# A change to a kernel

A Trainium2 kernel in raw Bass. Each change is traced through the code before it is run; then its result is given, and at the end why.

## The inputs

The reference program's inputs, by name, type and shape:

~~~text
x: float32 [32, 64, 128]
ctx_1024: float32 [32, 64, 128]
L0_xattn_Wq: float32 [128, 128]
L0_xattn_bq: float32 [128]
L0_xattn_Wk: float32 [128, 128]
L0_xattn_bk: float32 [128]
L0_xattn_Wv: float32 [128, 128]
L0_xattn_bv: float32 [128]
L0_xattn_Wo: float32 [128, 128]
L0_xattn_bo: float32 [128]
L0_ffn_w_gate: float32 [128, 8]
L0_ffn_w_g: float32 [8, 128, 176]
L0_ffn_w_u: float32 [8, 128, 176]
L0_ffn_w_d: float32 [8, 176, 128]
L1_xattn_Wq: float32 [128, 128]
L1_xattn_bq: float32 [128]
L1_xattn_Wk: float32 [128, 128]
L1_xattn_bk: float32 [128]
L1_xattn_Wv: float32 [128, 128]
L1_xattn_bv: float32 [128]
L1_xattn_Wo: float32 [128, 128]
L1_xattn_bo: float32 [128]
L1_ffn_gate_w: float32 [128, 8]
L1_ffn_W1: float32 [8, 128, 512]
L1_ffn_b1: float32 [8, 512]
L1_ffn_W2: float32 [8, 512, 128]
L1_ffn_b2: float32 [8, 128]
~~~

## The kernel

This version passes the check below. Parts that the changes do not touch are left out, as marked.

~~~python
import itertools
from contextlib import ExitStack
import numpy as np
import concourse.bass as bass
from concourse import mybir
F32 = mybir.dt.float32
F16 = mybir.dt.float16
BF16 = mybir.dt.bfloat16
U32 = mybir.dt.uint32
ALU = mybir.AluOpType
ACT = mybir.ActivationFunctionType
AX = mybir.AxisListType
P = 128
SEQ = 64
PER_TILE = P // SEQ
D = 128
HEADS = 16
HD = D // HEADS
PAIRS = HEADS // 2
# ... lines 20 to 22 left out
VW = HD + 1
EXPERTS = 8
# ... lines 25 to 32 left out
G = 4
EPS = 1e-5
WSCALE = 1024.0
ASCALE = 16.0
ROW = D + 4
SLOTS = 2048
ST = 256
EARLY = 12
MT0 = 5
MT1 = 18
MT = MT0 + MT1
# ... lines 44 to 50 stand in the diff
    if not isinstance(value, int) or value > 0:
        eng.wait_ge(sem, value)
def build(nc, a, out):
    tokens = a["x"].shape[0] * a["x"].shape[1]
    TILES = tokens // P
    GROUPS = TILES // G
    GT = G * P
    with ExitStack() as ctx:
        def sb(name, shape, dt):
            return ctx.enter_context(nc.sbuf_tensor(name, shape, dt))
        def sems(names, suffix=""):
            return {n: ctx.enter_context(nc.semaphore(n + suffix)) for n in names.split()}
# ... lines 63 to 72 left out
        ident = sb("ident", [P, P], F32)
        ident16 = sb("ident16", [P, P], F16)
        iota8 = sb("iota8", [P, EXPERTS], F32)
# ... lines 76 to 81 stand in the diff
        N_B1 = EXPERTS * STEPS1
        bias16 = sb("bias16", [P, 6], F32)
        bv_cols = sb("bv_cols", [P, 2, 2, 64], F16)
        bias_sum = sb("bias_sum", [33, 2, P], F32)
        bias_raw = sb("bias_raw", [33, 2, P], F32)
        bias_hi = sb("bias_hi", [33, 2, P], F16)
        bias_rows = sb("bias_rows", [P, 2, P], F16)
        wq32 = sb("wq32", [P, 2, P], F32)
        wo32 = sb("wo32", [P, 2, P], F32)
        identb = sb("identb", [P, P], BF16)
        minus_ones = sb("minus_ones", [P, HALF], BF16)
        gate_raw = sb("gate_raw", [P, 2, EXPERTS], F32)
        gate_w = sb("gate_w", [P, 2, 2, EXPERTS], F16)
        b2_rows = sb("b2_rows", [P, EXPERTS, D], F16)
        before16 = sb("before16", [P, P], F16)
        every16 = sb("every16", [P, P], F16)
# ... lines 98 to 111 left out
        vals_flat = sb("vals", [P, 2 * TILES * PER_TILE * PAIRS * 2 * VW], F16)
        vals = vals_flat[:, :].rearrange("p (i t b a h v) -> p i t b a h v", i=2, t=TILES, b=PER_TILE, a=PAIRS, h=2)
# ... lines 114 to 116 left out
        rows32 = w0_words[:, 0:TILES * ROW].rearrange("p (t r) -> p t r", r=ROW)
# ... lines 118 to 144 left out
        probs = carve([2, HEADS * SEQ], F32)
        pT = carve([2, 2, PAIRS, P], F16)
        p_f = carve([2, 4 * P], F32)
        mx = carve([2, HEADS], F32)
        m_cols = carve([2, P], BF16)
        m_T = carve([2, P], BF16)
        rden = carve([2, HEADS], F32)
        o_n = carve([2, P], F32)
        oT = carve([2, P], F32)
# ... lines 154 to 180 left out
        chosen16 = carve([TILES, EXPERTS], F16)
        ranked = carve([4, EXPERTS], F32)
        picked = carve([4, 2, EXPERTS], F32)
        place = carve([TILES, 2], F32).bitcast(U32)
# ... lines 185 to 187 left out
        done = carve([EXPERTS + 1], F32)
# ... lines 189 to 197 left out
        xT_now = fx[:, 0, 0:2 * P].rearrange("p (n k) -> p n k", n=2)
        xs_T = fx[:, 1, :].bitcast(F16).rearrange("p (m i k) -> p m i k", m=2, i=2)
        hid1 = area[:, 2048:6144].bitcast(F16).rearrange("p (n i k) -> p n i k", n=8, i=2)
        ys = [part[:, n, :, :] for part in (area[:, 6144:7168].rearrange("p (n h d) -> p n h d", n=4, h=2),
                                            fx[:, 2:4, :].rearrange("p g (m h d) -> p (g m) h d", m=2, h=2)) for n in range(4)]
        ps = ctx.enter_context(nc.psum_tensor("ps", [P, 8, 512], F32))
        half_bank = [ps[:, b, :].bitcast(F16) for b in range(8)]
        m_bank = ps[:, 7, 2 * P:2 * P + P // 2].bitcast(BF16)
        PARTS = ((0, 4), (4, 8), (8, 12), (12, 15), (15, 16))
        part_bank = (0, 1, 2, 3, 5)
        POOL_ROWS = 15
# ... lines 209 to 215 stand in the diff
        LD = [F[1][f"ld{n}"] for n in range(LOADS)]
        SO = [F[1][f"so{n}"] for n in range(OUTS)]
        SUM = [F[1][f"sum{n}"] for n in range(GROUPS)]
        sorted_rows = nc.dram_tensor("sorted_rows", (EXPERTS * SLOTS + ST, ROW), U32).ap()
# ... lines 220 to 230 left out
        c_dram = a["ctx_1024"].rearrange("b s d -> (b s) d").rearrange("(t p) d -> p t d", p=P)
        out_dram = out.rearrange("b s d -> (b s) d").rearrange("(t p) d -> p t d", p=P)
# ... lines 233 to 238 stand in the diff
            return part_chosen(t - 1)
        def row_slot(l, g):
            return g if l else g % 2
        def value_parts(j, h2):
            rows = slice(64 * h2, 64 * h2 + 64)
            f = ps[rows, 4 + j % 2, :].rearrange("p (s a h v) -> p s a h v", s=4, h=2, v=HD)[:, :, :, h2, :]
            hi, lo = (vals[rows, c, 2 * j:2 * j + 2, :, :, h2, 0:HD].rearrange("p t b a v -> p (t b) a v") for c in range(2))
# ... lines 246 to 248 left out
        def _(sp):
            sp.dma_start(ident[:, :], a["ident"]).then_inc(s["ids"], 16)
# ... lines 251 to 259 left out
            def place_keys(l, part):
# ... lines 261 to 265 left out
                for n in range(QUADS):
                    for j in range(QUAD):
                        rows = slice(32 * n + HD * j, 32 * n + HD * j + HD)
# ... lines 269 to 333 left out
        def _(act):
# ... lines 335 to 367 left out
            def attention(l):
                q = A
                def step(t):
# ... lines 371 to 374 left out
                    if alive(t + 1):
                        act.wait_ge(q["p_ps"], 2 * T + 3)
                        positive_wait(act, q["o_ps"], T)
                        nc.scalar.activation(pT[:, (t + 1) % 2, 0, 0:4, :], ps[:, 4, :].rearrange("p (a b) -> p a b", a=4),
                                             ACT.Copy).then_inc(q["p_hi"], 1)
                    if alive(t + 2):
                        act.wait_ge(q["mt_ps"], T + 3)
                        positive_wait(act, q["fold"], 2 * T + 2)
                        nc.scalar.activation(m_T[:, t % 2, :], m_bank, ACT.Copy).then_inc(q["mt"], 1)
                    if alive(t + 1):
                        act.wait_ge(q["p_ps"], 2 * T + 4)
                        nc.scalar.activation(pT[:, (t + 1) % 2, 0, 4:8, :], ps[:, 5, :].rearrange("p (a b) -> p a b", a=4),
                                             ACT.Copy).then_inc(q["p_hi"], 1)
# ... lines 388 to 394 stand in the diff
                        for h in range(2):
                            act.wait_ge(q["fold"], 2 * T + 5 + h)
# ... lines 397 to 403 stand in the diff
                        rows_normalise(t - 2)
                    if l == 0 and t in PIECE_STEPS:
# ... lines 406 to 411 left out
                for t in range(-3, TILES + 1):
                    step(t)
            def rows_normalise(j):
                act.wait_ge(F[1]["nm"], j + 1)
                nc.scalar.activation(rows32[:, j, 0:D], x[:, j, :], ACT.Identity, bias=shift[:, j:j + 1], scale=rstd[:, j:j + 1]).then_inc(F[1]["xh"], 1)
# ... lines 417 to 421 left out
            def routing_high(q, p):
                t0, t1 = PARTS[p]
                act.wait_ge(q["xt_ps"], p + 1)
                nc.scalar.activation(xTa[:, 0, t0 * P:t1 * P], ps[:, part_bank[p], 0:(t1 - t0) * P], ACT.Copy).then_inc(q["xt_hi"], 1)
            def sort_rows():
                q = F[1]
                for t in range(TILES + 1, TILES + 4):
                    if alive(t - 2):
                        rows_normalise(t - 2)
                    if alive(t - 3):
                        turned_rows(t - 3)
                act.wait_ge(q["pr"], 1)
                nc.scalar.activation(prob[:, :, 1], diff, ACT.Exp).then_inc(q["ex"], 1)
                nc.scalar.activation(act_warm[:, 1:2], minus_half[:, :], ACT.Gelu)
# ... lines 436 to 557 left out
        def _(pool):
# ... lines 559 to 580 left out
            def attention(l):
                q = A
                def step(t):
                    T = TILES * l + t
                    if l == 1 and alive(t - 2):
                        j = t - 2
                        pool.wait_ge(s["ag"], j + 3 * TILES + 1)
                        nc.gpsimd.tensor_tensor(rstd[:, j:j + 1], mv[:, j, 1:2], minus_half[:, 0:1], ALU.pow).then_inc(s["rs"], 1)
                    if l == 0 and alive(t - 2):
                        j = t - 2
                        rstds(j, 1, j + TILES, j % 2)
                        if j < POOL_ROWS:
                            pool.wait_ge(s["rs"], j + (2 * l + 1) * TILES + 1)
                            nc.gpsimd.tensor_scalar(rows_now[j // G][:, j % G * P:(j % G + 1) * P], x[:, j, :], mv[:, j, 0:1], rstd[:, j:j + 1],
                                                    ALU.subtract, ALU.mult).then_inc(F[l]["xh"], 1)
                    if alive(t + 3):
                        v = (t + 3) % 2
                        pool.wait_ge(q["mx"], 2 * T + 8)
                        positive_wait(pool, q["mt_ps"], T + 2)
                        m4 = mx[:, v, :].rearrange("p (n j) -> p n j", n=QUADS)
                        m_hi, m_lo = (m_cols[:, v, :].rearrange("p (n c j) -> p n c j", n=QUADS, j=QUAD)[:, :, c, :] for c in range(2))
# ... lines 602 to 627 stand in the diff
                nc.gpsimd.tensor_tensor(b2_rows[32:33, :, :], b2_raw[32:33, :, :], b2_hi[32:33, :, :], ALU.subtract).then_inc(s["b2"], 1)
                pool.wait_ge(s["b2"], 35)
# ... lines 630 to 637 left out
            for n in range(N0):
                pool.wait_ge(q["hi"], n + 1)
                nc.gpsimd.tensor_tensor(hid[:, n % 4, 1, :], gated[:, n % 4, :], hid[:, n % 4, 0, :],
                                        ALU.subtract).then_inc(q["lo"], 1)
# ... lines 642 to 648 left out
                row_normalise(1, t)
            pool.wait_ge(s["init"], 16 * (5 + FILLS + 1))
# ... lines 651 to 658 stand in the diff
                for h in range(2):
                    nc.gpsimd.indirect_dma_start(out=expert_sums, out_offset=bass.IndirectOffsetOnAxis(ap=to_row[:, j, h:h + 1], axis=0),
                                                 in_=ys[j % OUTS][:, h, :], in_offset=None).then_inc(SO[j % OUTS], 16)
        @block.vector
        def _(dve):
# ... lines 664 to 671 left out
            nc.vector.memset(bias_rows[:, :, :], 0.0).then_inc(s["ones"], 1)
# ... lines 673 to 735 left out
            def attention(l):
                q = A
                inv = 1 / ASCALE ** 2
                hh = HEADS // 2
                def statistics(t):
                    dve.wait_ge(q["res"], TILES * l + t + 1)
                    positive_wait(dve, s["agg"], t + ((2 * l + 1) * TILES - 1))
                    spread(t, t % 2)
                    dve.wait_ge(s["st"], t + (2 * l + 1) * TILES + 1)
                    positive_wait(dve, s["ag"], t + ((2 * l + 1) * TILES - 1))
                    if l == 1:
                        positive_wait(dve, F[1]["nm"], t - 1)
                    mean_var(t % 2)
                    if l == 1:
                        dve.wait_ge(s["agg"], t + 3 * TILES + 1)
                        nc.vector.tensor_scalar(mv[:, t, 1:2], mv_now[:, t % 2, 1:2], EPS, None, ALU.add).then_inc(s["ag"], 1)
                def row_shift(t):
# ... lines 753 to 761 stand in the diff
                    if l == 0 and t == -1:
                        output_bias()
# ... lines 764 to 789 stand in the diff
                        low(F[l], 0)
                    if l == 0 and t == TILES - 2:
# ... lines 792 to 796 left out
                    if alive(t + 3):
                        v = (t + 3) % 2
                        dve.wait_ge(q["s_ps"], T + 4)
                        positive_wait(dve, q["ml"], T + 2)
                        for h in range(2):
# ... lines 802 to 822 stand in the diff
                if i is not None:
                    choose(i)
# ... lines 825 to 836 stand in the diff
                r, n = slice(t0, t1), t1 - t0
                c = 320 + EXPERTS * (t0 % 4)
                dve.wait_ge(q["lg_ps"], t1)
                nc.vector.tensor_copy(logits[:, r, :], ps[:, 7, c:c + n * EXPERTS].rearrange("p (t e) -> p t e", e=EXPERTS)).then_inc(q["lg"], 1)
                dve.wait_ge(q["lg"], i + 1)
                for t in range(t0, t1):
                    nc.vector.max(top_v[:, t, :], logits[:, t, :]).then_inc(q["top"], 1)
                for t in range(t0, t1):
                    dve.wait_ge(q["top"], t + 1)
                    nc.vector.max_index(top_i[:, t, :], top_v[:, t, :], logits[:, t, :]).then_inc(q["idx"], 1)
                dve.wait_ge(q["idx"], t1)
                nc.vector.tensor_copy(rows32[:, r, D:D + 2], top_i[:, r, 0:2]).then_inc(q["rk"], 1)
                dve.wait_ge(q["rk"], next(rank_steps))
                nc.vector.tensor_tensor(pick[:, r, :, :], iota8[:, :].unsqueeze(1).unsqueeze(1).broadcast_to([P, n, 2, EXPERTS]),
                                        rows32[:, r, D:D + 2].unsqueeze(3).broadcast_to([P, n, 2, EXPERTS]), ALU.is_equal).then_inc(q["rk"], 1)
                dve.wait_ge(q["rk"], next(rank_steps))
                nc.vector.tensor_tensor(chosen16[:, r, :], pick[:, r, 0, :], pick[:, r, 1, :], ALU.add).then_inc(q["a16"], 1)
            def locate(i):
                q = F[1]
                t0, t1 = SORT_PARTS[i]
                r, n = slice(t0, t1), t1 - t0
                dve.wait_ge(q["rk_ps"], i + 1)
                base = first_row if i == 0 else bases[:, i % 2, :]
                nc.vector.tensor_tensor(ranked[:, 0:n, :], ps[:, 7, 352:352 + n * EXPERTS].rearrange("p (t e) -> p t e", e=EXPERTS),
                                        base.unsqueeze(1).broadcast_to([P, n, EXPERTS]), ALU.add).then_inc(q["rk"], 1)
                nc.vector.tensor_tensor(bases[:, (i + 1) % 2, :], ps[:, 7, 384:392], base, ALU.add).then_inc(q["bs"], 1)
                dve.wait_ge(q["rk"], next(rank_steps))
                nc.vector.tensor_tensor(picked[:, 0:n, :, :], pick[:, r, :, :], ranked[:, 0:n, :].unsqueeze(2).broadcast_to([P, n, 2, EXPERTS]),
                                        ALU.mult).then_inc(q["rk"], 1)
                dve.wait_ge(q["rk"], next(rank_steps))
                with nc.allow_low_precision(reason="row numbers, whole and below 2 ** 15"):
                    nc.vector.tensor_reduce(place[:, r, :], picked[:, 0:n, :, :], axis=AX.X, op=ALU.add).then_inc(q["place"], 1)
                dve.wait_ge(q["place"], i + 1)
# ... lines 870 to 877 stand in the diff
                q = F[1]
                dve.wait_ge(q["ex"], 1)
                nc.vector.tensor_scalar(diff, prob[:, :, 1], 1.0, None, ALU.add).then_inc(q["pr"], 1)
                dve.wait_ge(q["pr"], 2)
                nc.vector.reciprocal(prob[:, :, 0], diff).then_inc(q["pr"], 1)
                dve.wait_ge(q["pr"], 3)
                nc.vector.tensor_tensor(prob[:, :, 1], prob[:, :, 1], prob[:, :, 0], ALU.mult).then_inc(q["pr"], 1)
            over_e = lambda ap, n: ap.unsqueeze(1).broadcast_to([P, n, EXPERTS])
            over_t = lambda ap, n: ap.unsqueeze(2).broadcast_to([P, n, EXPERTS])
            def whole_tiles():
                q = F[1]
                nc.vector.tensor_tensor(spans, counts.unsqueeze(2).broadcast_to([P, EXPERTS, 8]),
                                        multiples.unsqueeze(1).broadcast_to([P, EXPERTS, 8]), ALU.is_gt).then_inc(q["rk"], 1)
# ... lines 891 to 919 left out
            def early_counts():
                q = F[1]
                nc.vector.scalar_tensor_tensor(counts, bases[:, 0, :], 1.0 - ST, first_row, ALU.add, ALU.subtract).then_inc(q["rk"], 1)
                dve.wait_ge(q["rk"], next(rank_steps))
                nc.vector.memset(done[:, EXPERTS:EXPERTS + 1], 0.0).then_inc(q["rk"], 1)
                dve.wait_ge(q["rk"], next(rank_steps))
                whole_tiles()
            def early_tiles():
                q = F[1]
                last_tiles(tiles_of)
                nc.vector.tensor_tensor(begin, ends, tiles_of, ALU.subtract).then_inc(q["rk"], 1)
                dve.wait_ge(q["rk"], next(rank_steps))
                tile_experts(0, MT0)
            def early_rows():
                q = F[1]
                tile_rows(0, MT0, tiles_of)
                nc.vector.tensor_scalar(begin, begin, float(MT0), None, ALU.min).then_inc(q["rk"], 1)
                dve.wait_ge(q["rk"], next(rank_steps))
                nc.vector.scalar_tensor_tensor(done[:, 0:EXPERTS], ends, float(MT0), begin, ALU.min, ALU.subtract).then_inc(q["rk"], 1)
                dve.wait_ge(q["rk"], next(rank_steps))
                nc.vector.tensor_tensor(done_step, done[:, 1:EXPERTS + 1], done[:, 0:EXPERTS], ALU.subtract).then_inc(q["rk"], 1)
                dve.wait_ge(q["rk"], next(rank_steps))
                nc.vector.tensor_scalar(first_done, done[:, 0:1], float(ST), None, ALU.mult).then_inc(q["rk"], 1)
                dve.wait_ge(q["rk"], next(rank_steps))
# ... lines 944 to 1089 left out
                        nc.vector.scalar_tensor_tensor(x[:, t, :], sums[:, 0, t, :], prob[:, t, 0:1], x[:, t, :], ALU.mult, ALU.add).then_inc(q["add"], 1)
# ... lines 1091 to 1094 left out
                        nc.vector.tensor_tensor(x[:, t0:t0 + 2, :], x[:, t0:t0 + 2, :], sums[:, 1, t0:t0 + 2, :], ALU.add).then_inc(q["add"], 1)
# ... lines 1096 to 1104 left out
            for g in range(GROUPS):
# ... lines 1106 to 1114 left out
                if g == 2:
                    dve.wait_ge(s["ld_s"], 16 * (1 + 4 + 2 + 1))
# ... lines 1117 to 1122 stand in the diff
            keys_low(1, 0)
            keys_low(1, 1)
# ... lines 1125 to 1133 left out
            sort_rows()
            experts1()
        @block.tensor
        def _(pe):
            def three(dst, lhs, rhs, start=True, stop=True, **kw):
                pe.matmul(dst, lhs[0], rhs[0], start=start, stop=False, **kw)
                pe.matmul(dst, lhs[0], rhs[1], start=False, stop=False, **kw)
                return pe.matmul(dst, lhs[1], rhs[0], start=False, stop=stop, **kw)
            pe.wait_ge(s["ids"], 16)
            def transpose_weights(l):
                pe.wait_ge((s["ld_w0"], s["ld_w1"])[l], 16 * 4)
                for n in range(4):
                    mm = pe.transpose(ps[:, 6, n * P:(n + 1) * P], w_raw[:, 4 * l + n, :], ident[:, :])
# ... lines 1147 to 1150 left out
            def transpose_context(g):
                pe.wait_ge((s["ld_c0"], s["ld_c1"], s["ld_c2"], s["ld_c3"])[g], 16)
                positive_wait(pe, s["ct_lo"], g - 1)
                for n in range(G):
                    mm = pe.transpose(ps[:, g % 2, n * P:(n + 1) * P], ctx_raw[:, G * g + n, :], ident[:, :])
# ... lines 1156 to 1164 left out
            def project_values(l, j):
# ... lines 1166 to 1169 left out
                for n in range(4):
                    c = [ctx_T[:, i, (4 * j + n) * SEQ:(4 * j + n + 1) * SEQ] for i in range(2)]
                    for ci, wi in ((0, 0), (0, 1), (1, 0)):
                        for h2 in range(2):
                            mm = pe.matmul(ps[64 * h2:64 * h2 + 64, 4 + j % 2, n * P:(n + 1) * P], c[ci], wv[wi],
                                           start=(ci + wi == 0), stop=(ci == 1))
                mm.then_inc(KV["v_ps"], 1)
            def turn_queries(l, g):
# ... lines 1178 to 1180 left out
                for k in range(G):
                    mm = pe.transpose(ps[:, 6, k * P:(k + 1) * P], fx[:, row_slot(l, g), k * P:(k + 1) * P], ident[:, :])
# ... lines 1183 to 1188 left out
            def output_bias():
                pe.wait_ge(s["wt_lo"], 2)
                pe.wait_ge(s["bv"], 4)
                for l in range(2):
                    mm = three(ps[0:64, 6, l * P:(l + 1) * P], (bv_cols[:, l, 0, :], bv_cols[:, l, 1, :]), W(l, "o"))
                mm.then_inc(s["bo_ps"], 1)
            def attention(l):
                q = A
# ... lines 1197 to 1214 stand in the diff
                        bank7_read(t)
                    if alive(t + 2):
                        pe.wait_ge(q["ml"], T + 3)
                        positive_wait(pe, q["mt"], T + 2)
                        positive_wait(pe, q["res"], min(T - 1, TILES * (l + 1)))
                        pe.transpose(m_bank, m_cols[:, t % 2, :], identb[:, :]).then_inc(q["mt_ps"], 1)
                    if alive(t + 3):
# ... lines 1222 to 1226 left out
                        positive_wait(pe, q["ex"], 2 * T + 4)
                        scores(t + 3, v, 0).then_inc(q["s_half"], 1)
                    if alive(t - 1):
                        pe.wait_ge(q["on"], 2 * T)
                        if l == 1 and alive(t - 3):
# ... lines 1232 to 1238 stand in the diff
                        for h in range(2):
                            r = slice(64 * h, 64 * h + 64)
                            pe.matmul(ps[:, 2 * v + h, :], m_T[r, v, :], minus_ones[r, :], start=False, stop=True,
                                      skip_group_check=True).then_inc(q["fold"], 1)
# ... lines 1243 to 1250 left out
                    if l == 0 and t == TILES:
                        part_logits(l, 2)
# ... lines 1253 to 1258 stand in the diff
                    if alive(t - 1):
# ... lines 1260 to 1282 stand in the diff
                        rows = slice(32 * n, 32 * n + 32)
                        qi, ki = ((0, 0), (0, 1), (1, 0))[i]
                        for b in range(PER_TILE):
                            tok = slice(P * t + SEQ * b, P * t + SEQ * b + SEQ)
# ... lines 1287 to 1294 stand in the diff
                if part_ranked(t - 1) is not None:
                    pe.wait_ge(F[1]["bs"], part_ranked(t - 1) + 1)
            def turn_row(j):
                q = F[1]
                pe.wait_ge(q["xh"], j + 1)
# ... lines 1300 to 1330 stand in the diff
                if p < 2:
                    pe.wait_ge(A["ex"], 2 * TILES * l + 2 * (TILES - 1))
                elif p < 4:
                    pe.wait_ge(A["ex"], 2 * TILES * (l + 1))
                else:
                    pe.wait_ge(A["p_f"], TILES * (l + 1))
                for t in range(t0, t1):
                    if t < POOL_ROWS:
                        pe.wait_ge(q["xh"], t + 1)
                    else:
                        pe.wait_ge(q["xd"], t - POOL_ROWS + 1)
                    mm = pe.transpose(ps[:, part_bank[p], (t - t0) * P:(t - t0 + 1) * P], rows_now[t // G][:, t % G * P:(t % G + 1) * P], ident[:, :])
                mm.then_inc(q["xt_ps"], 1)
            def part_logits(l, p):
                q = F[l]
                t0, t1 = PARTS[p]
                pe.wait_ge(s["small_lo"], 1)
                pe.wait_ge(q["xt_lo"], p + 1)
                for t in range(t0, t1):
                    r = slice(t * P, (t + 1) * P)
                    mm = three(ps[:, part_bank[p], (t - t0) * EXPERTS:(t - t0 + 1) * EXPERTS], (xTa[:, 0, r], xTa[:, 1, r]),
                               (gate_w[:, l, 0, :], gate_w[:, l, 1, :]))
                mm.then_inc(q["lg_ps"], 1)
            def routing(l):
# ... lines 1355 to 1364 left out
                for t in range(TILES):
                    c = (t % 8) * P
                    mm = pe.transpose(half_bank[6 + t // 8][:, c:c + P], comb16[:, t, :], ident16[:, :])
                    if t % 8 == 7:
                        mm.then_inc(q["ct_ps"], 1)
            def down(dst, h, w, first, last):
                for t in range(G):
                    r = slice(t * P, (t + 1) * P)
                    mm = three(dst[:, r], (h[:, 0, r], h[:, 1, r]), w, start=first and t == 0, stop=last, skip_group_check=True)
                return mm
            def place0(n):
                i, k = divmod(n, K0)
                f = slice((k % STEPS0) * P, (k % STEPS0 + 1) * P)
                tok = slice(1024 * i + GT * (k // STEPS0), 1024 * i + GT * (k // STEPS0) + GT)
# ... lines 1379 to 1407 left out
            def experts1():
# ... lines 1409 to 1433 left out
                def down(j, e):
# ... lines 1435 to 1440 left out
                    for f in range(STEPS1):
# ... lines 1442 to 1445 left out
                        for h in range(2):
                            r = slice((2 * (f % 2) + h) * P, (2 * (f % 2) + h + 1) * P)
                            mm = three(dst[h], (hid1[:, n % 8, 0, r], hid1[:, n % 8, 1, r]), w,
# ... lines 1449 to 1488 left out
            pe.wait_ge(F[0]["res"], GROUPS)
            turn_queries(1, 0)
            for g in range(GROUPS):
                project_values(1, VALUES_AT[g][0])
                if g == 0:
                    pe.wait_ge(F[0]["res"], GROUPS + 1)
                project_queries(1, g)
                for j in VALUES_AT[g][1:]:
                    project_values(1, j)
# ... lines 1498 to 1504 stand in the diff
    for r in (HI_ROW, LO_ROW):
        rows[r + np.arange(HID0) // M0, np.arange(HID0)] = 1
# ... lines 1507 to 1521 left out
    earlier = (lane < np.arange(P)[None, :]).astype(np.float16)
# ... lines 1523 to 1539 left out
~~~

## The check

Each version is built for the chip and then run in the instruction-level simulator with its race detector on. The run must end, and the outputs must be finite and agree with the reference within bounds. A version can fail by a data race, a semaphore race, a deadlock, NaN or inf, wrong values, a read of memory that it has not written, or a refusal by the build. The simulator fills memory that was never written with NaN and refuses most reads of bytes that still belong to an earlier tile. The race detector takes semaphore waits and drains, with what follows from them, as order. Queue order serves between TensorE's matmuls and transposes, except in the row-tile case below; on another engine it does not order a compute instruction's write after an earlier compute instruction's read, whatever the distance. It also counts as data races, when nothing orders them, two engines on one PSUM bank and 32-partition quadrant, reads included; two matmuls from different row tiles of one tiling mode into one bank and quadrant; and two Pool instructions in which different Q7 cores both read or both write the same 16 partitions, the cores being counted from each operand's start partition. A wait on an engine's compute instruction covers its earlier compute instructions. Most reads of SBUF or PSUM bytes last written under another tensor's name are refused, padding included.

## Change 1, to the kernel above

~~~diff
--- before.py
+++ after.py
@@ -44,7 +44,10 @@
 LOADS = 4
 OUTS = 8
 FILLS = 16
-SORT_PARTS = ((0, 4), (4, 8), (8, 10), (10, EARLY), (EARLY, 14), (14, 15), (15, 16))
+SORT_PARTS = ((0, 4), (4, 8), (8, 10), (10, EARLY), (EARLY, 16))
+SUB_FROM = 8
+LAST = 14
+STORED = {8: 2, 9: 4, 10: 6, 11: 8, 12: 11, 13: 13, 14: 16, 15: 18, 16: 19}
 TABLE = 192
 HI_ROW, LO_ROW = 0, 32
 def positive_wait(eng, sem, value):
@@ -76,6 +79,7 @@
         expert_rows = sb("expert_rows", [P, HID0], F16)
         two_rows = sb("two_rows", [P, P], F16)
         w_raw = sb("w_raw", [P, 8, P], F32)
+        minus_ident16 = w_raw[:, 0, 0:P // 2].bitcast(F16)
         wT = sb("wT", [P, 2, 8, P], F16)
         col_raw = sb("col_raw", [P, P], F32)
         cols = sb("cols", [P, P], F32)
@@ -209,7 +213,7 @@
         s = sems("ld_x0 ld_x1 ld_x2 ld_x3 ld_c0 ld_c1 ld_c2 ld_c3 ld_w0 ld_w1 ld_k ld_s col_ps cols ids ones wt_ps wt_hi wt_lo ct_ps ct_hi ct_lo "
                  "small_hi small_lo zero st agg ag rs out_d ch0_in ch_in0 ch_in1 ch_hi ch_lo init bv bo_ps bo b2")
         KV = sems("k_ps k_hi k_lo v_ps v_hi v_lo kd0 kd1 xh xt_ps xt q_ps q_hi q_lo", "_kv")
-        A = sems("s_half s_ps mx mh ml mt_ps mt fold ex p_ps p_hi p_f p_lo p_lop o_ps rd on ot_ps ot y_ps res", "_a")
+        A = sems("s_half s_ps mx mh ml mt_ps mt fold ex p_ps p_hi p_sub p_f p_lo p_lop o_ps rd on ot_ps ot y_ps res", "_a")
         F = [sems("xh xt_ps xt_hi lg_ps lg top idx ex pr up act hi lo down "
                   + ("gu xd xt_lo oh cb c16 ct_ps ct_a ct_d res t1 gt", "sa a16 rk_ps rk bs place tbl b1_ps b1 slots_ps xs_hi xs_lo gate y "
                      "tok nm wq sc ld0 ld1 ld2 ld3 so0 so1 so2 so3 so4 so5 so6 so7 sum0 sum1 sum2 sum3 add")[l], f"_f{l}") for l in range(2)]
@@ -233,6 +237,12 @@
         W_NAMES = [f"L{l}_xattn_W{n}" for l in range(2) for n in "qkvo"]
         def alive(t):
             return not isinstance(t, int) or 0 <= t < TILES
+        def turned_by_pe(l, t):
+            return l == 1 and t >= SUB_FROM
+        def out_bank(l, t):
+            return (0, 1)[t - LAST] if l == 1 and t >= LAST else 6
+        def y_bank(l, t):
+            return (2, 3)[t - LAST] if l == 1 and t >= LAST else 7
         def part_chosen(t):
             return next((p for p, (t0, t1) in enumerate(SORT_PARTS) if t == t1 + 2), None)
         def part_ranked(t):
@@ -388,7 +398,7 @@
                     if alive(t - 1):
                         act.wait_ge(q["ot_ps"], T)
                         positive_wait(act, q["y_ps"], T - 2)
-                        nc.scalar.activation(oT[:, (t - 1) % 2, :], ps[:, 7, 0:P], ACT.Copy).then_inc(q["ot"], 1)
+                        nc.scalar.activation(oT[:, (t - 1) % 2, :], ps[:, y_bank(l, t - 1), 0:P], ACT.Copy).then_inc(q["ot"], 1)
                     if l == 1 and alive(t - 3):
                         turned_rows(t - 3)
                     if alive(t + 2):
@@ -397,7 +407,11 @@
                             positive_wait(act, q["p_ps"], 2 * T + 1 + h)
                             nc.scalar.activation(probs[:, t % 2, h * HALF:(h + 1) * HALF], ps[:, 2 * (t % 2) + h, :], ACT.Exp,
                                                  scale=float(HD) ** -0.5 / ASCALE ** 2).then_inc(q["ex"], 1)
-                    if alive(t + 1):
+                    if alive(t + 1) and turned_by_pe(l, t + 1):
+                        act.wait_ge(q["p_sub"], t + 2 - SUB_FROM)
+                        nc.scalar.activation(pT[:, (t + 1) % 2, 1, 4:8, :], ps[:, 5, :].rearrange("p (a b) -> p a b", a=4),
+                                             ACT.Copy).then_inc(q["p_f"], 1)
+                    elif alive(t + 1):
                         positive_wait(act, q["p_lop"], T)
                         nc.scalar.activation(p_f[:, (t + 1) % 2, :], ps[:, 5, :], ACT.Copy).then_inc(q["p_f"], 1)
                     if l == 1 and alive(t - 2):
@@ -602,26 +616,27 @@
                         nc.gpsimd.tensor_copy(m_hi, m4).then_inc(q["mh"], 1)
                         pool.wait_ge(q["mh"], T + 4)
                         nc.gpsimd.tensor_tensor(m_lo, m4, m_hi, ALU.subtract).then_inc(q["ml"], 1)
-                    if alive(t + 1):
+                    if alive(t + 1) and not turned_by_pe(l, t + 1):
                         pool.wait_ge(q["p_f"], T + 2)
                         pool.wait_ge(q["p_hi"], 2 * T + 4)
                         positive_wait(pool, q["o_ps"], T)
                         nc.gpsimd.tensor_tensor(pT[:, (t + 1) % 2, 1, 4:8, :].rearrange("p a b -> p (a b)"), p_f[:, (t + 1) % 2, :],
                                                 pT[:, (t + 1) % 2, 0, 4:8, :].rearrange("p a b -> p (a b)"), ALU.subtract).then_inc(q["p_lop"], 1)
-                    if l == 1 and TILES // 2 <= t <= TILES:
-                        scatter(t - TILES // 2)
+                    if l == 1 and t in STORED:
+                        for d in range(STORED.get(t - 1, 0), STORED[t]):
+                            scatter(d // 2, d % 2)
                 pool.wait_ge(KV["q_ps"], GROUPS * (l + 1))
                 for t in range(-3, TILES + 2):
                     step(t)
-            def scatter(t):
-                q = F[1]
-                if t == 0:
-                    pool.wait_ge(q["tok"], 1)
-                pool.wait_ge(q["place"], next(p for p, (t0, t1) in enumerate(SORT_PARTS) if t0 <= t < t1) + 1)
-                pool.wait_ge(q["xh"], t + 1)
-                for c in range(2):
-                    nc.gpsimd.indirect_dma_start(out=sorted_rows, out_offset=bass.IndirectOffsetOnAxis(ap=place[:, t, c:c + 1], axis=0),
-                                                 in_=rows32[:, t, :].bitcast(U32), in_offset=None).then_inc(q["sa"] if t < EARLY else q["sc"], 16)
+            def scatter(t, c):
+                q = F[1]
+                if c == 0:
+                    if t == 0:
+                        pool.wait_ge(q["tok"], 1)
+                    pool.wait_ge(q["place"], next(p for p, (t0, t1) in enumerate(SORT_PARTS) if t0 <= t < t1) + 1)
+                    pool.wait_ge(q["xh"], t + 1)
+                nc.gpsimd.indirect_dma_start(out=sorted_rows, out_offset=bass.IndirectOffsetOnAxis(ap=place[:, t, c:c + 1], axis=0),
+                                             in_=rows32[:, t, :].bitcast(U32), in_offset=None).then_inc(q["sa"] if t < EARLY else q["sc"], 16)
             def output_bias_rows():
                 pool.wait_ge(s["rs"], 2 * TILES)
                 pool.wait_ge(s["b2"], 34)
@@ -651,8 +666,8 @@
             nc.gpsimd.tensor_copy(rows32[:, :, D + 2], token_id).then_inc(F[1]["tok"], 1)
             attention(1)
             q = F[1]
-            for t in range(TILES // 2 + 1, TILES):
-                scatter(t)
+            for d in range(STORED[TILES], 2 * TILES):
+                scatter(d // 2, d % 2)
             for j in range(MT):
                 pool.wait_ge(q["gate"], j + 1)
                 pool.wait_ge(q["y"], j + 1)
@@ -753,9 +768,30 @@
                     dve.wait_ge(s["rs"], t + 3 * TILES + 1)
                     nc.vector.scalar_tensor_tensor(shift[:, t:t + 1], mv_now[:, t % 2, 0:1], -1.0, rstd[:, t:t + 1],
                                                    ALU.mult, ALU.mult).then_inc(F[1]["nm"], 1)
+                def outputs(t):
+                    T, u = TILES * l + t + 1, t % 2
+                    dve.wait_ge(q["o_ps"], T)
+                    o = ps[:, out_bank(l, t), 0:PAIRS * PER_TILE * 2 * VW].rearrange("p (a b h v) -> p a b h v", b=2, h=2, v=VW)
+                    nc.vector.reciprocal(rden[:, u, :].rearrange("p (a h) -> p a h", h=2), o[:, :, 0, :, HD]).then_inc(q["rd"], 1)
+                    dve.wait_ge(q["rd"], T)
+                    positive_wait(dve, q["ot_ps"], T - 2)
+                    for b in range(PER_TILE):
+                        rows = slice(64 * b, 64 * b + 64)
+                        nc.vector.tensor_tensor(
+                            o_n[rows, u, :].rearrange("p (a h v) -> p a h v", h=2, v=HD), o[rows, :, b, :, 0:HD],
+                            rden[rows, u, :].rearrange("p (a h o) -> p a h o", h=2, o=1).broadcast_to([64, PAIRS, 2, HD]),
+                            ALU.mult).then_inc(q["on"], 1)
+                def first_low(t):
+                    T = TILES * l + t
+                    dve.wait_ge(q["p_hi"], 2 * T + 1)
+                    positive_wait(dve, q["o_ps"], T - 1)
+                    nc.vector.tensor_tensor(pT[:, t % 2, 1, 0:4, :].rearrange("p a b -> p (a b)"), ps[:, 4, :],
+                                            pT[:, t % 2, 0, 0:4, :].rearrange("p a b -> p (a b)"), ALU.subtract).then_inc(q["p_lo"], 1)
+                def residual(t):
+                    dve.wait_ge(q["y_ps"], TILES * l + t + 1)
+                    nc.vector.scalar_tensor_tensor(x[:, t, :], ps[:, y_bank(l, t), P:2 * P], inv, x[:, t, :], ALU.mult, ALU.add).then_inc(q["res"], 1)
                 def step(t):
                     T = TILES * l + t
-                    u = (t - 1) % 2
                     if l == 1 and t == -2:
                         values_low(1, 6)
                         values_low(1, 7)
@@ -764,26 +800,13 @@
                     if l == 0 and t == 1:
                         small_operands()
                     if alive(t - 1):
-                        dve.wait_ge(q["o_ps"], T)
-                        o = ps[:, 6, 0:PAIRS * PER_TILE * 2 * VW].rearrange("p (a b h v) -> p a b h v", b=2, h=2, v=VW)
-                        nc.vector.reciprocal(rden[:, u, :].rearrange("p (a h) -> p a h", h=2), o[:, :, 0, :, HD]).then_inc(q["rd"], 1)
-                        dve.wait_ge(q["rd"], T)
-                        positive_wait(dve, q["ot_ps"], T - 2)
-                        for b in range(PER_TILE):
-                            rows = slice(64 * b, 64 * b + 64)
-                            nc.vector.tensor_tensor(
-                                o_n[rows, u, :].rearrange("p (a h v) -> p a h v", h=2, v=HD), o[rows, :, b, :, 0:HD],
-                                rden[rows, u, :].rearrange("p (a h o) -> p a h o", h=2, o=1).broadcast_to([64, PAIRS, 2, HD]),
-                                ALU.mult).then_inc(q["on"], 1)
+                        outputs(t - 1)
                     if l == 0 and t == TILES - 1:
                         low(F[l], 2)
                     if l == 0 and t == TILES:
                         rank(F[l], 1)
                     if alive(t + 1):
-                        dve.wait_ge(q["p_hi"], 2 * T + 3)
-                        positive_wait(dve, q["o_ps"], T)
-                        nc.vector.tensor_tensor(pT[:, (t + 1) % 2, 1, 0:4, :].rearrange("p a b -> p (a b)"), ps[:, 4, :],
-                                                pT[:, (t + 1) % 2, 0, 0:4, :].rearrange("p a b -> p (a b)"), ALU.subtract).then_inc(q["p_lo"], 1)
+                        first_low(t + 1)
                     if alive(t - 2):
                         statistics(t - 2)
                     if l == 0 and t == TILES - 2:
@@ -802,21 +825,42 @@
                             nc.vector.tensor_reduce(mx[:, v, h * hh:(h + 1) * hh], ps[:, 2 * v + h, :].rearrange("p (h k) -> p h k", k=SEQ),
                                                     axis=AX.X, op=ALU.max).then_inc(q["mx"], 1)
                     if alive(t - 1):
-                        dve.wait_ge(q["y_ps"], T)
-                        nc.vector.scalar_tensor_tensor(x[:, t - 1, :], ps[:, 7, P:2 * P], inv, x[:, t - 1, :], ALU.mult, ALU.add).then_inc(q["res"], 1)
+                        residual(t - 1)
                     if l == 1 and alive(t - 2):
                         row_shift(t - 2)
-                    if l == 1 and t == TILES:
-                        statistics(t - 1)
-                        row_shift(t - 1)
                     if l == 1:
                         sort_step(t)
                     if l == 0 and t in PIECE_STEPS:
                         chunk0_low(PIECE_STEPS.index(t))
-                for t in range(-3, TILES + 1):
+                def last_steps():
+                    outputs(LAST - 1)
+                    first_low(LAST + 1)
+                    statistics(LAST - 2)
+                    outputs(LAST)
+                    residual(LAST - 1)
+                    row_shift(LAST - 2)
+                    choose(3)
+                    statistics(LAST - 1)
+                    outputs(LAST + 1)
+                    residual(LAST)
+                    row_shift(LAST - 1)
+                    locate(3)
+                    early_counts()
+                    statistics(LAST)
+                    residual(LAST + 1)
+                    row_shift(LAST)
+                    early_tiles()
+                    statistics(LAST + 1)
+                    row_shift(LAST + 1)
+                    early_rows()
+                    choose(4)
+                    locate(4)
+                for t in range(-3, TILES + 1 if l == 0 else LAST):
                     step(t)
                 if l == 0:
                     statistics(TILES - 1)
+                else:
+                    last_steps()
             rank_steps = itertools.count(1)
             def sort_step(t):
                 i = part_chosen(t)
@@ -825,12 +869,6 @@
                 i = part_ranked(t)
                 if i is not None:
                     locate(i)
-                if t == EARLY + 3:
-                    early_counts()
-                if t == EARLY + 4:
-                    early_tiles()
-                if t == EARLY + 5:
-                    early_rows()
             def choose(i):
                 q = F[1]
                 t0, t1 = SORT_PARTS[i]
@@ -870,8 +908,6 @@
                 dve.wait_ge(q["bs"], i + 1)
             def sort_rows():
                 q = F[1]
-                for t in range(TILES + 1, TILES + 4):
-                    sort_step(t)
                 dve.wait_ge(q["top"], TILES)
                 nc.vector.tensor_tensor(diff, top_v[:, :, 1], top_v[:, :, 0], ALU.subtract).then_inc(q["pr"], 1)
             def shares():
@@ -1117,6 +1153,7 @@
                     nc.vector.tensor_copy(minus_ones[:, :], ones_raw).then_inc(s["ones"], 1)
                 queries_low(0, g)
             weights_low(1)
+            nc.vector.tensor_scalar(minus_ident16, ident[:, :], -1.0, None, ALU.mult)
             attention(0)
             routing(0)
             experts0()
@@ -1197,18 +1234,49 @@
                 if l == 0:
                     pe.wait_ge(s["ones"], 9)
                 pe.wait_ge(KV["q_lo"], GROUPS * (l + 1))
-                def step(t):
-                    T = TILES * l + t
-                    if alive(t + 1):
+                def turn_probs(t):
+                        T = TILES * l + t - 1
                         for h in range(2):
                             pe.wait_ge(q["ex"], 2 * T + 3 + h)
-                            if l == 1 and t == -1:
+                            if l == 1 and t == 0:
                                 pe.wait_ge(KV["v_lo"], 4 * GROUPS * 2)
                             positive_wait(pe, (q["p_lo"], q["p_f"])[h], T + 1)
                             for n in range(4):
                                 c = (4 * h + n) * P
-                                mm = pe.transpose(ps[:, 4 + h, n * P:(n + 1) * P], probs[:, (t + 1) % 2, c:c + P], ident[:, :])
+                                mm = pe.matmul(ps[:, 4 + h, n * P:(n + 1) * P], probs[:, t % 2, c:c + P], ident[:, :], is_transpose=True,
+                                               start=(n == 0), stop=(n == 3), skip_group_check=True)
                             mm.then_inc(q["p_ps"], 1)
+                def take_upper(t):
+                    pe.wait_ge(q["p_hi"], 2 * (TILES * l + t) + 2)
+                    pe.matmul(ps[:, 5, :], minus_ident16, pT[:, t % 2, 0, 4:8, :].rearrange("p a b -> p (a b)"), start=False, stop=True,
+                              skip_group_check=True).then_inc(q["p_sub"], 1)
+                def turn_output(t):
+                    pe.transpose(ps[:, y_bank(l, t), 0:P], o_n[:, t % 2, :], ident[:, :]).then_inc(q["ot_ps"], 1)
+                def project_output(t):
+                    pe.wait_ge(q["ot"], TILES * l + t + 1)
+                    dst = ps[:, y_bank(l, t), P:2 * P]
+                    pe.matmul(dst, oT[:, t % 2, :], wo32[:, l, :], start=True, stop=False)
+                    pe.matmul(dst, two_rows[:, :], bias_rows[:, l, :], start=False, stop=True).then_inc(q["y_ps"], 1)
+                def weigh_values(t):
+                    T = TILES * l + t
+                    pe.wait_ge(q["p_hi"], 2 * T + 2)
+                    pe.wait_ge(q["p_lo"], T + 1)
+                    if turned_by_pe(l, t):
+                        pe.wait_ge(q["p_f"], T + 1)
+                    else:
+                        pe.wait_ge(q["p_lop"], T + 1)
+                    if out_bank(l, t) == 6:
+                        positive_wait(pe, q["on"], 2 * T)
+                    for n in range(PAIRS):
+                        w = PER_TILE * 2 * VW
+                        mm = three(ps[:, out_bank(l, t), n * w:(n + 1) * w].rearrange("p (b v) -> p b v", b=PER_TILE),
+                                   (pT[:, t % 2, 0, n, :], pT[:, t % 2, 1, n, :]),
+                                   [vals[:, i, t, :, n, :, :].rearrange("p b h v -> p b (h v)") for i in range(2)])
+                    mm.then_inc(q["o_ps"], 1)
+                def step(t):
+                    T = TILES * l + t
+                    if alive(t + 1):
+                        turn_probs(t + 1)
                     if l == 0 and t == -2:
                         output_bias()
                     if l == 1:
@@ -1232,7 +1300,7 @@
                             turn_row(t - 3)
                         pe.wait_ge(q["mt"], min(T + 3, TILES * (l + 1)))
                         positive_wait(pe, q["res"], T - 1)
-                        pe.transpose(ps[:, 7, 0:P], o_n[:, (t - 1) % 2, :], ident[:, :]).then_inc(q["ot_ps"], 1)
+                        turn_output(t - 1)
                     if alive(t + 2):
                         v = t % 2
                         pe.wait_ge(q["mt"], T + 3)
@@ -1253,6 +1321,8 @@
                     if alive(t + 3):
                         pe.wait_ge(q["s_half"], T + 4)
                         scores(t + 3, (t + 3) % 2, 1).then_inc(q["s_ps"], 1)
+                    if alive(t + 1) and turned_by_pe(l, t + 1):
+                        take_upper(t + 1)
                     if l == 1 and t == -3:
                         project_values(1, 6)
                         project_values(1, 7)
@@ -1260,23 +1330,42 @@
                         pe.wait_ge(q["ot"], T)
                         if l == 1:
                             sort_step(t)
-                        dst = ps[:, 7, P:2 * P]
-                        pe.matmul(dst, oT[:, (t - 1) % 2, :], wo32[:, l, :], start=True, stop=False)
-                        pe.matmul(dst, two_rows[:, :], bias_rows[:, l, :], start=False, stop=True).then_inc(q["y_ps"], 1)
+                        project_output(t - 1)
                     if alive(t):
-                        pe.wait_ge(q["p_hi"], 2 * T + 2)
-                        pe.wait_ge(q["p_lo"], T + 1)
-                        pe.wait_ge(q["p_lop"], T + 1)
-                        positive_wait(pe, q["on"], 2 * T)
                         if l == 1 and alive(t - 3):
                             pe.wait_ge(F[1]["xt_hi"], t - 2)
                         if l == 0 and t == 0:
                             pe.wait_ge(s["bo"], 5)
-                        for n in range(PAIRS):
-                            w = PER_TILE * 2 * VW
-                            mm = three(ps[:, 6, n * w:(n + 1) * w].rearrange("p (b v) -> p b v", b=PER_TILE), (pT[:, t % 2, 0, n, :], pT[:, t % 2, 1, n, :]),
-                                       [vals[:, i, t, :, n, :, :].rearrange("p b h v -> p b (h v)") for i in range(2)])
-                        mm.then_inc(q["o_ps"], 1)
+                        weigh_values(t)
+                def last_steps():
+                    done = TILES * l
+                    turn_probs(LAST + 1)
+                    weigh_values(LAST)
+                    bank7_read(LAST)
+                    pe.wait_ge(q["on"], 2 * (done + LAST))
+                    pe.wait_ge(q["res"], done + LAST - 1)
+                    turn_row(LAST - 3)
+                    turn_output(LAST - 1)
+                    take_upper(LAST + 1)
+                    row_logits(LAST - 3)
+                    project_output(LAST - 1)
+                    weigh_values(LAST + 1)
+                    pe.wait_ge(q["on"], 2 * (done + LAST + 1))
+                    turn_output(LAST)
+                    project_output(LAST)
+                    turn_row(LAST - 2)
+                    bank7_read(LAST + 1)
+                    pe.wait_ge(q["res"], done + LAST)
+                    part_ranks(3)
+                    row_logits(LAST - 2)
+                    pe.wait_ge(q["on"], 2 * (done + LAST + 2))
+                    turn_output(LAST + 1)
+                    project_output(LAST + 1)
+                    bank7_read(LAST + 2)
+                    for j in range(LAST - 1, TILES):
+                        turn_row(j)
+                        row_logits(j)
+                    part_ranks(4)
                 def scores(t, v, odd):
                     for first, i in ((0, 0), (0, 1), (2, 0), (0, 2), (2, 1), (2, 2)):
                         n = first + odd
@@ -1287,8 +1376,10 @@
                             mm = pe.matmul(ps[64 * b:64 * b + 64, 2 * v + n // 2, HALF // 2 * odd:HALF // 2 * (odd + 1)].rearrange("p (j k) -> p j k", j=QUAD),
                                            q_T[rows, qi, tok], keys[rows, ki, :, tok], start=(odd == 0 and i == 0), stop=False, skip_group_check=True)
                     return mm
-                for t in range(-3, TILES + 1):
+                for t in range(-3, TILES + 1 if l == 0 else LAST):
                     step(t)
+                if l == 1:
+                    last_steps()
             def bank7_read(t):
                 if part_chosen(t - 1) is not None:
                     pe.wait_ge(F[1]["lg"], part_chosen(t - 1) + 1)
@@ -1300,31 +1391,28 @@
                 positive_wait(pe, q["xt_hi"], j)
                 pe.transpose(ps[:, 6, 3 * P:4 * P], rows32[:, j, 0:D], ident[:, :]).then_inc(q["xt_ps"], 1)
             def sort_step(t):
-                q = F[1]
                 i = part_ranked(t)
                 if i is not None:
-                    pe.wait_ge(q["a16"], i + 1)
-                    t0, t1 = SORT_PARTS[i]
-                    for j in range(t0, t1):
-                        c = 352 + EXPERTS * (j - t0)
-                        pe.matmul(ps[:, 7, c:c + EXPERTS], before16[:, :], chosen16[:, j, :], start=True, stop=(j == t0))
-                        for k in range(t0, j):
-                            pe.matmul(ps[:, 7, c:c + EXPERTS], every16[:, :], chosen16[:, k, :], start=False, stop=(k == j - 1))
-                    for j in range(t0, t1):
-                        mm = pe.matmul(ps[:, 7, 384:392], every16[:, :], chosen16[:, j, :], start=(j == t0), stop=(j == t1 - 1))
-                    mm.then_inc(q["rk_ps"], 1)
+                    part_ranks(i)
                 if alive(t - 3):
-                    j = t - 3
-                    pe.wait_ge(q["xt_hi"], j + 1)
-                    pe.matmul(ps[:, 7, 320 + EXPERTS * (j % 4):328 + EXPERTS * (j % 4)], xT_now[:, j % 2, :], gate_raw[:, 1, :],
-                              start=True, stop=True).then_inc(q["lg_ps"], 1)
-            def sort_rows():
-                for t in range(TILES + 1, TILES + 4):
-                    bank7_read(t)
-                    if alive(t - 3):
-                        turn_row(t - 3)
-                    sort_step(t)
-                bank7_read(TILES + 4)
+                    row_logits(t - 3)
+            def part_ranks(i):
+                q = F[1]
+                pe.wait_ge(q["a16"], i + 1)
+                t0, t1 = SORT_PARTS[i]
+                for j in range(t0, t1):
+                    c = 352 + EXPERTS * (j - t0)
+                    pe.matmul(ps[:, 7, c:c + EXPERTS], before16[:, :], chosen16[:, j, :], start=True, stop=(j == t0))
+                    for k in range(t0, j):
+                        pe.matmul(ps[:, 7, c:c + EXPERTS], every16[:, :], chosen16[:, k, :], start=False, stop=(k == j - 1))
+                for j in range(t0, t1):
+                    mm = pe.matmul(ps[:, 7, 384:392], every16[:, :], chosen16[:, j, :], start=(j == t0), stop=(j == t1 - 1))
+                mm.then_inc(q["rk_ps"], 1)
+            def row_logits(j):
+                q = F[1]
+                pe.wait_ge(q["xt_hi"], j + 1)
+                pe.matmul(ps[:, 7, 320 + EXPERTS * (j % 4):328 + EXPERTS * (j % 4)], xT_now[:, j % 2, :], gate_raw[:, 1, :],
+                          start=True, stop=True).then_inc(q["lg_ps"], 1)
             def turn_part(l, p):
                 q = F[l]
                 t0, t1 = PARTS[p]
@@ -1498,7 +1586,6 @@
                 if g + 1 < GROUPS:
                     turn_queries(1, g + 1)
             attention(1)
-            sort_rows()
             experts1()
 def constants():
     rows = np.zeros((P, HID0), np.float16)
~~~

### Trace

1. Hunks in order.
 - SORT_PARTS becomes five parts, the last (12,16); SUB_FROM=8, LAST=14 and STORED are new.
 - `minus_ident16` aliases `w_raw[:, 0, 0:64]` as F16 [P,128].
 - Semaphore `p_sub` is added.
 - `turned_by_pe`, `out_bank` (6, or 0/1) and `y_bank` (7, or 2/3) are new.
 - ACT: `oT` is read from `y_bank`; for layer 1, t>=8, the low half of pT comes from bank 5 after `p_sub`.
 - Pool: the subtraction is skipped there; scatters follow STORED.
 - DVE: step is split into helpers, with `last_steps`; `early_*` calls move; `minus_ident16` is written after `weights_low(1)`.
 - PE: transposes become matmul with is_transpose and start=(n==0); `take_upper`, `last_steps`, `part_ranks` and `row_logits` are new; `sort_rows` is removed.

2. `minus_ident16`: is the old w_raw content still needed? `transpose_weights` reads w_raw[:, 4l+n] on PE; block 0 belongs to layer 0. `weights_low(1)` runs on DVE after layer 1's weights were transposed, and its wait, which follows PE's later transposes, covers the earlier ones. The slot is 512 bytes, 64 F32 words give 128 F16; sizes agree. The write has no `then_inc`. PE's reader `take_upper` first runs for tile 8 of layer 1, after waits on `p_lo`, `on` and others that DVE incremented much later; a wait on an engine's compute instruction covers its earlier compute instructions. "Read of bytes last written under another tensor's name": the alias is the same tensor w_raw. The write is F32 to F16 in SBUF, legal.

3. `take_upper` arithmetic. Bank 5 holds the fp32 transpose of probs. lhsT is minus identity F16, rhs is pT high F16 [128,512]. Result: bank 5 minus high, if the matmul accumulates. The Trainium skill's PSUM page says an fp32 transpose sets the bits, and a matmul without `first_mm` adds where the bit is set. `start=(n == 0)` clears the bank once, then blocks n=1..3 find clear bits and overwrite, setting theirs. All 512 columns are then set. With start on every block only the last would remain set, so the changed flags are what makes the sum work. `stop=(n==3)` followed by start=False is allowed by skip_group_check. For an fp32 transpose the output dtype F32 matches.

4. Bank 5 order. The ACT high copy of bank 5 increments `p_hi` to 2T+4; `take_upper(t)` waits `p_hi >= 2*(16l+t)+2`, the same second copy for tile t. ACT then waits `p_sub >= t+2-8` for tile t+1=8: 1. Correct. PE rewriting bank 5: `turn_probs(t)` h=1 waits `p_f >= T+1`, with inner T=16l+t-1, so 16l+t, tile t-1's p_f. ACT's second read incremented it. Good. Bank 4: `p_lo >= 16l+t`. Good. pT slot reuse by ACT's low write: ACT waited `o_ps >= T` at the first high copy, meaning tile t-1 completed; slot (t+1)%2 was used by tile t-1. Good. Its first high copy also follows Pool's earlier writes via o_ps.

5. ACT program order against PE in a middle step t=8 of layer 1. ACT: high0(9), mt for t+2, high1(9), oT(7), exp for 10, then p_f(9) requires p_sub 2. PE: turn_probs(9), maxima transpose, scores half, turn_output(7), fold(10), scores odd, take_upper(9), project_output(7), weigh(8). take_upper needs high1(9), which precedes. ACT oT(7) needs ot_ps, before. Exp needs fold, before. No cycle. `weigh_values(8)` needs p_f 16+9, issued by ACT at t=7. At t=7 ACT p_f(8) through p_sub=1, PE take_upper(8) in step 7. Good.

6. Pool's skipped `p_lop`: the weigh uses p_f for t>=8. `p_f` wait of Pool is absent from there. ACT's `positive_wait(act, q["p_lop"], T)` holds only for the else branch, tile ≤7. Good; no later reader needs p_lop above 24.

7. PE `last_steps`, done=16. Last loop step is t=13. It did turn_probs(14), turn_output(12), fold(15), take_upper(14), sort_step(13), project_output(12), weigh(13). Scores stop at tile 15, in step 12. Maxima all done.
 - turn_probs(15): ex 2·30+3.. = 63, 64; fold for 15 in step 13, ACT exp at t=13. p_lo≥31 is tile 14: DVE step 13 first_low(14). p_f 31: ACT step 13. Fine.
 - weigh_values(14): p_hi 62, p_lo 31, p_f 31; out_bank 0, no `on` wait. Bank 0's scores for tile 14 (v=0, banks 0,1) were read by ACT exp with ex 61, 62; turn_probs(15) waited 63 and 64, covering. DVE's max reads earlier. Good. Bank 1 (tile 15 output): same. Banks 2,3 held tile 15 scores; ex 64 covered by turn_probs.
 - bank7_read(14): part_chosen(13): t1+2=13 none; t1=12 gives 14, 10 gives 12. part_ranked is left out; probably t1+3. From the old `t == EARLY+3: early_counts` after locate, part 3 is ranked at step 15 and chosen at step 14.

8. Sort timing. In-loop steps to 13 handle parts 0 (choose 6), 1 (10), 2 (12), and ranked 2 at 13. choose(3) follows in last_steps, needing lg_ps 12: row_logits(11). PE loop's sort_step(13) did row_logits(10), then last_steps row_logits(11) = LAST-3. lg_ps 12 reached. bank7_read(14) would wait on part_ranked(13)=2, `bs>=3`, produced by DVE step 13 sort_step. Good.
 DVE order: outputs(13) [o_ps 30], first_low(15) [p_hi 63], statistics(12) [res 29, from step 13], outputs(14) [o_ps 31], residual(13) [y_ps 30], row_shift(12), choose(3).
 PE: after `on >= 60` (outputs 13 gives 2·30=60) and `res>=29`, turn_row(11) needs xh 12 from ACT: ACT step 13 does rows_normalise(11) . turn_output(13) in bank 6? y_bank(13)=7. take_upper(15) needs p_hi 64. project_output(13) needs ot 30 from ACT step 14.

9. ACT step 14 order: high0(15), (t+2=16 dead), high1(15), oT(13) [ot_ps 30], turned_rows(11), p_f(15) [p_sub 8], rows_normalise(12) [nm 13]. PE: turn_row(11), turn_output(13), take_upper(15), row_logits(11) [xt_hi 12], project, weigh(15) [p_f 32]. Closes. nm 13 comes from row_shift(12), after residual(13) [y_ps 30], no dependency on weigh(15). Its outputs(14) needs o_ps 31. Good.
 ACT step 15: oT(14) [ot_ps 31], turned_rows(12) [xt_ps 13], rows_normalise(13) [nm 14]. PE: on≥62, turn_output(14), project(14) [ot 31], turn_row(12) [xh 13], bank7_read(15): part_chosen(14)=3, `lg>=4` by choose(3); res 30 by residual(13).
 part_ranks(3) [a16 4], row_logits(12). on≥64 is outputs(15), o_ps 32. DVE: statistics(13), outputs(15), residual(14) [y_ps 31], row_shift(13), locate(3) [rk_ps 4]. turn_output(15). bank7_read(16): part_ranked(15)=3, bs 4.

10. Bank 7 sharing: is a PE write to bank 7 unordered against a reader? row_logits(11) writes bank 7; ACT's read of bank 7 for oT(13) comes after turn_output(13). In the loop, `sort_step(t)` (ranks, then logits) is followed by `project_output`, and DVE's `residual` waits `y_ps` for it before `locate`, so every bank 7 write of that step is finished. For row_logits(11): ACT's oT(13) read precedes turned_rows(11), so `xt_hi` 12 orders it; choose(3) follows residual(13), whose `y_ps` 30 comes after row_logits(11) and project_output(13). Those close.

11. The same question for part_ranks(3). PE issues project_output(14) (now bank 3-free of bank 7: y_bank(14)=2), then part_ranks(3) with `rk_ps` to 4, then row_logits(12), a matmul into `ps[:, 7, 320:328]` (12%4=0), waiting only `xt_hi >= 13`. DVE's locate(3) waits `rk_ps >= 4` and reads `ps[:, 7, 352:368]` and `ps[:, 7, 384:392]`.
 Does anything earlier on DVE wait for row_logits(12)? residual(14) waits `y_ps` 31, issued before part_ranks(3). outputs(15) waits `o_ps` 32, earlier still. statistics(13) and row_shift(13) wait `res` 30 and Pool's `rs` 62, which descend from residual(13). choose(3) waited `lg_ps` 12; row_logits(12) makes it 13, first awaited by choose(4).
 In the other direction, `xt_hi` 13 comes from turned_rows(12), which needs turn_row(12) and not locate(3). PE's wait on `bs` 4 stands in bank7_read(16), after row_logits(12). So the write by PE and the read by DVE share bank 7 and all four quadrants, unordered.
 The Trainium skill's PSUM page says disjoint columns of one bank and quadrant still collide, reads included.

12. Remaining places. Scatter counts: STORED to 19 by step 16, then d=19..31, total 32, 12·2 in `sa`. Step 8 does d=0,1; `place` 1 is long done. part_ranks(4) has four tiles, 352..383, clear of 384. locate(4) follows all row_logits, and choose(4) waits `lg_ps` 16 first, so it has no such gap. early_counts reads bases[:,0] after locate(3), whose next index is (3+1)%2=0; correct.

13. Forecast: the lengthened tail removed the `y_ps` order that had separated logits from locate, since tile 14's projection moved ahead of the ranks into bank 2. The pair row_logits(12) and locate(3) lacks an order on every schedule, and nothing earlier blocks the run. A data race on PSUM bank 7 is expected.

Verdict before the run: it fails with a data race (chance of passing: 8 in 100).

### Result

The version failed with a data race.

~~~text
PsumBankConflict: PSUM bank conflict (core 0): DVE READ(ps) and the earlier PE WRITE(ps) both use PSUM bank 7, partitions 0-31, and nothing orders them: the earlier instruction is PE instruction #3448 and engine DVE is only synchronized with PE instructions through #3447.
Prior Instruction I-9419 :  PE Matmult wait:S[xt_hi_f1]>=13 out=[dt.float32@ps_set+3904:[[4096, 128], [1, 8]]] in=[dt.float32@gate_raw_set+8:[[16, 128], [1, 8]], dt.float32@area_set+7168:[[13136, 128], [1, 128]]] start_tensor_calc=True stop_tensor_calc=True tile_size=(128, 128) tile_position=(0, 0)  update:S[lg_ps_f1]++1
Current Instruction I-4441 : DVE TensorTensor wait:S[rk_ps_f1]>=4 out=[dt.float32@area_set+12432:[[13136, 128], [1, 16]]] in=[dt.float32@ps_set+3936:[[4096, 128], [1, 16]], dt.float32@area_set+12568:[[13136, 128], [0, 2], [1, 8]]] op=AluOpType.add  update:S[rk_f1]++1
~~~

## Trying a fix

Step 11 found it: `row_logits(12)` is PE #3448 (`xt_hi` 13), while `locate(3)` reads bank 7 after `rk_ps` 4, which covers only #3447. Issued before `part_ranks(3)`, it falls under that wait. The removed final `bs` wait may leave a similar gap, should `experts1` reuse bank 7 with no other wait that covers `locate(4)`.

~~~diff
--- before.py
+++ after.py
@@ -1357,6 +1357,6 @@
                     bank7_read(LAST + 1)
                     pe.wait_ge(q["res"], done + LAST)
+                    row_logits(LAST - 2)
                     part_ranks(3)
-                    row_logits(LAST - 2)
                     pe.wait_ge(q["on"], 2 * (done + LAST + 2))
                     turn_output(LAST + 1)
@@ -1367,4 +1367,5 @@
                         row_logits(j)
                     part_ranks(4)
+                    pe.wait_ge(F[1]["bs"], 5)
                 def scores(t, v, odd):
                     for first, i in ((0, 0), (0, 1), (2, 0), (0, 2), (2, 1), (2, 2)):
~~~

`rk_ps` 4 now follows `row_logits(12)`, so both reads in `locate(3)` are ordered. `xt_hi` 13 needs no PE work later than `turn_row(12)`, already issued, and `lg` 4 protects the read in `choose(3)`. `locate(4)` raises `bs` to 5 without later PE work, so no cycle appears. The remaining risk is a fault in left-out expert code that the first race hid, such as a changed count or bank reuse. Chance of passing: 81 in 100.

The patched version passed the check.

The run confirms that the patched version passes; it was not run on a chip. The swap cures the fault, while `pe.wait_ge(F[1]["bs"], 5)` adds order that no message asked for. It rests on a guess at the left-out `experts1`. `part_ranks(3)` now also waits behind `xt_hi` 13, and the start of PE's expert work behind the `bs` increment of `locate(4)`. Whether the second wait orders anything that was free before rests on the left-out `experts1`.

## Why change 1 failed

The deciding rule, that two engines on one bank and quadrant need an order even for disjoint columns, is in the check and the Trainium skill's PSUM page. By that page a chip is harmed when the two overlap in time: `PSUM_COLLISION` and mostly wrong data read.

In the passing kernel, the loop followed `sort_step` with the projection that raised `y_ps`, which DVE awaited before `locate`. In the old `sort_rows` tail, `choose` waited for a later `lg_ps` before `locate`.

The trace in hindsight. Step 11 decided it, and its names and counts hold. Step 2 rested on left-out lines for the waits inside `weights_low(1)`. Step 7 is wrong that `part_ranked` is left out: its line `return part_chosen(t - 1)` is printed and gives t1+3. The pass of the patched version settles, in the simulator, the doubts about the `minus_ident16` alias, the accumulation of `take_upper`, the reuse of banks 0 to 3 and the scatter counts. None of these was run on a chip.

To carry over. When a tail is reordered so that projections move to other banks, check for each PSUM bank and quadrant still shared that a wait of the reader, at the read or before it, covers the last write there which PE can issue before the reader's release.
